# Sandwich-normalised transformer layer with sliding-window attention and gated feed-forward

A Trainium2 kernel in raw Bass, and a series of changes to it. Each change is traced through the code, then its result is given.

Each engine runs its own instruction stream, and counted semaphores order every hand-over between them. The first stage walks four batches: the vector engine normalises `x_in`, the tensor engine transposes it into banks 4 to 7 and projects it in banks 0 to 3, and queries, keys and values go to DRAM scratch. Float32 operands are split into a high and a low part, and three partial products are summed in PSUM. The attention stage runs 32 units per step through lagged phases (`scores`, `exps`, `transpose`, `split`, `weigh`, `take`), with rings of four slots and alternating banks. Output projection, a second normalisation with residual, and the feed-forward loops with a final normalisation and residual complete the layer.

## The inputs

The reference program's inputs, by name, type and shape:

~~~text
L0_attn_x: float32 [4, 512, 512]
L0_attn_wq: float32 [2048, 512]
L0_attn_wk: float32 [512, 512]
L0_attn_wv: float32 [512, 512]
L0_attn_wo: float32 [512, 2048]
L0_attn_q_norm_w: float32 [2048]
L0_attn_k_norm_w: float32 [512]
L0_ffn_gate_w: float32 [1408, 512]
L0_ffn_up_w: float32 [1408, 512]
L0_ffn_down_w: float32 [512, 1408]
L0_ffn_gate_s: float32 [1408]
L0_ffn_up_s: float32 [1408]
L0_ffn_down_s: float32 [512]
~~~

## The kernel

This version passes the check below. Parts that the changes do not touch are left out, as marked.

~~~python
from contextlib import ExitStack
import concourse.bass as bass
import numpy as np
from concourse import mybir
F32 = mybir.dt.float32
F32R = mybir.dt.float32r
F16 = mybir.dt.float16
ACT = mybir.ActivationFunctionType
ALU = mybir.AluOpType
P = 128
B, T, D = 4, 512, 512
H, G, HD = 32, 8, 64
REP = H // G
WINDOW = 256
INTER = 1408
KC = D // P
TT = T // P
QC, KVC = H * HD // P, G * HD // P
WQKV = (H + 2 * G) * HD
NB = WINDOW // P + 1
WIN = NB * P
IC = INTER // P
RMS_EPS, LN_EPS = 1e-6, 1e-5
BIG = 1e30
VSCALE = 1024.0
NGEMM = QC + KVC + TT
NSQ = QC + KVC - 2
TAIL_BANKS = (6, 4)
QK_RING = 4
LATE = 6
WBLOCKS = WQKV // T
WEIGHTS_DUE = (1, 5, 9, 13, QC + 2)
UNITS = 2 * TT * REP
LAG = TT + 1
STEP = 6
START = 2
LAGS = {"split": 3, "scores": 0, "transpose": 2, "exps": 0, "invert_sums": 1, "weigh": 4, "take": 5}
OF_FOUR_HEADS = ("invert_sums", "take")
DRAIN = max(LAGS.values())
RING = 4
PIECE = 3
DMA = 16
RATIO = 2.0 ** (-8.0 / H)
TINY = 1e-30
CONSTANTS = 6
# ... lines 46 to 57 left out
def feed_forward_pieces():
    return [(kind, c, min(PIECE, IC - c)) for c in range(0, IC, PIECE) for kind in ("gate", "up", "down")]
SCHEDULE = projection_schedule()
PIECES = feed_forward_pieces()
# ... lines 62 to 72 left out
def due(n, u):
    for stage, lag in LAGS.items():
        nn, uu = (n, u - lag) if u >= lag else (n - 1, UNITS + u - lag)
        if uu < UNITS and not (isinstance(nn, int) and nn < 0) and (stage not in OF_FOUR_HEADS or uu % REP == REP - 1):
            yield stage, nn, uu
def at_least(eng, sem, value):
    if isinstance(value, int) and value <= 0:
        return
    eng.wait_ge(sem, value)
def part_products(a_hi, a_lo, b_hi, b_lo):
    return ((a_hi, b_hi), (a_lo, b_hi), (a_hi, b_lo))
def window(i):
    first = max(0, i - NB + 1)
    return first, i - first + 1, (first - i + NB - 1) * P
def qk_stores(b, f):
    return DMA * ((QC + KVC) // QK_RING * b + f // QK_RING)
def sandwich_layer(nc, x, wqT, wkT, wvT, woT, q_norm, k_norm, gateT, upT, downT, gate_s, up_s, down_s, out):
# ... lines 90 to 92 left out
    q_scr = nc.dram_tensor("q_scr", [B * H, HD, 2, T], F32, kind="Internal").ap()
    k_scr = nc.dram_tensor("k_scr", [B * G, HD, 2, T], F32, kind="Internal").ap()
    v_scr = nc.dram_tensor("v_scr", [B * G, P, TT, 2 * HD], F16, kind="Internal").ap()
    o_scr = nc.dram_tensor("o_scr", [B * TT, TT, P, 2 * REP * HD], F32, kind="Internal").ap()
    vn_scr = nc.dram_tensor("vn_scr", [P, G * HD], F32, kind="Internal").ap()
    z_scr = nc.dram_tensor("z_scr", [B * TT, P, D], F32, kind="Internal").ap()
    with ExitStack() as ctx:
        def sb(scope, name, shape, dt=F32):
            return scope.enter_context(nc.sbuf_tensor(name, shape, dt))
        def sem(name):
            return ctx.enter_context(nc.semaphore(name))
        def sems(names):
            return [sem(name) for name in names.split()]
        bank = [ctx.enter_context(nc.psum_tensor(f"bank{i}", [P, 512], F32)) for i in range(8)]
# ... lines 107 to 160 left out
        with ExitStack() as s4:
# ... lines 162 to 170 left out
            lo_counts = sb(s4, "lo_counts", [P, len(PIECES)])
            lo_count = sb(s4, "lo_count", [P, 1])
            lo_total = sb(s4, "lo_total", [1, 1])
            silu = sb(s4, "silu", [P, T])
            hid = sb(s4, "hid", [P, T])
            h_hi = sb(s4, "h_hi", [P, 2, T], F32R)
            h_lo = sb(s4, "h_lo", [P, 2, T], F32R)
            for at in range(PIECE, IC, PIECE):
                size = min(PIECE, IC - at)
                gu.append(sb(s4, f"gu{at // PIECE}", [P, 2, KC, 2, size * P], F32R))
                dn.append(sb(s4, f"dn{at // PIECE}", [P, 2, size, D], F32R))
            y_s = sb(s4, "y_s", [P, TT, D])
            z_res = sb(s4, "z_res", [P, TT, D])
        const_ready, x_loaded, norm_loaded, norm_ready, vn_stored = sems(
            "const_ready x_loaded norm_loaded norm_ready vn_stored")
        w_loaded, tile_in = sems("w_loaded0 w_loaded1"), sems("tile_in0 tile_in1 tile_in2 tile_in3")
        w_hi_ready, w_ready, v_squared, v_norm_psum, v_norm_ready, v_inv_ready, v_scaled = sems(
            "w_hi_ready w_ready v_squared v_norm_psum v_norm_ready v_inv_ready v_scaled")
        ln_stats, ln_moments, ln_var, ln_rstd, ln_done = sems("ln_stats ln_moments ln_var ln_rstd ln_done")
        xT_psum, xT_hi_ready, xT_ready, gemm_done = sems("xT_psum xT_hi_ready xT_ready gemm_done")
        raw_ready, sq_ready, acc_ready, ssq_psum, root_ready, inv_ready = sems(
            "raw_ready sq_ready acc_ready ssq_psum root_ready inv_ready")
        scaled, qk_hi_ready, qk_ready, v_hi_ready, v_ready = sems("scaled qk_hi_ready qk_ready v_hi_ready v_ready")
        qk_stored, v_stored = sems("qk_stored0 qk_stored1 qk_stored2 qk_stored3"), sem("v_stored")
        held = sem("held")
        heads_loaded, v_loaded, o_stored, wo_loaded = sems("heads_loaded0 heads_loaded1"), sems("v_loaded0 v_loaded1"), sems("o_stored0 o_stored1 o_stored2 o_stored3"), sem("wo_loaded")
        dist_ready, bias_ready, vn_loaded = sems("dist_ready bias_ready vn_loaded")
        s_psum, u_ready, p_ready, pT_psum, pT_hi_ready, pT_ready, pv_done = sems(
            "s_psum u_ready p_ready pT_psum pT_hi_ready pT_ready pv_done")
        inv_sum_ready, o_raw_ready, o_mid_ready, o_ready = sems(
            "inv_sum_ready o_raw_ready o_mid_ready o_ready")
        wo_hi_ready, wo_ready, tile_loaded, res1_loaded, oT_psum, oT_hi_ready, oT_ready, oT_used = sems(
            "wo_hi_ready wo_ready tile_loaded res1_loaded oT_psum oT_hi_ready oT_ready oT_used")
        y_stats, y_moments, y_var, y_rstd, y_normed, z_ready, z_stored = sems(
            "y_stats y_moments y_var y_rstd y_normed z_ready z_stored")
        lo_ready, lo_counted, lo_summed = sems("lo_ready lo_counted lo_summed")
# ... lines 207 to 209 left out
        zT_psum, zT_hi_ready, zT_ready, gu_psum, silu_ready, hid_ready, h_hi_ready, h_ready = sems(
            "zT_psum zT_hi_ready zT_ready gu_psum silu_ready hid_ready h_hi_ready h_ready")
        down_done, ys_ready, f_stats, f_moments, f_var, f_rstd, f_normed, f_sum, res_loaded, out_stored = sems(
            "down_done ys_ready f_stats f_moments f_var f_rstd f_normed f_sum res_loaded out_stored")
        def piece(j):
            kind, at, size = PIECES[j]
            if kind == "down":
                src = f_stage[:, j % 2, 0:size * D].rearrange("p (c d) -> p c d", c=size)
                return (src, *(dn[at // PIECE][:, part] for part in range(2)))
            src = f_stage[:, j % 2, 0:KC * P * size].rearrange("p (k n) -> p k n", k=KC)
            g = ("gate", "up").index(kind)
            return (src, *(gu[at // PIECE][:, part, :, g] for part in range(2)))
        block = ctx.enter_context(nc.Block())
        def hold(eng):
            eng.sem_inc(held, 1)
        @block.sync
        def _(sp):
            w_src = [wqT[:, T * j:T * j + T] for j in range(H * HD // T)] + [wkT, wvT]
            def load_weights(j):
                at_least(sp, w_ready, j - 1)
                sp.dma_start(w_stage[:, j % 2], w_src[j].rearrange("(k p) n -> p k n", p=P)).then_inc(w_loaded[j % 2], DMA)
            for i in range(TT):
                sp.dma_start(x_in[:, i], x_t[0, :, i]).then_inc(tile_in[i], DMA)
            load_weights(0)
            sp.dma_start(qn_raw[:], q_norm).then_inc(norm_loaded, DMA)
            sp.dma_start(norm_w[:, QC:], k_norm).then_inc(norm_loaded, DMA)
            for j in range(1, WBLOCKS):
                load_weights(j)
            def project(b, last=False):
                if not last:
                    sp.wait_ge(xT_psum, KC * b + KC)
                    sp.dma_start(x_in[:], x_t[bass.ds(b + 1, 1)].rearrange("a p i d -> p (a i) d")).then_inc(x_loaded, DMA)
                for kind, n in SCHEDULE:
                    if kind == "gemm" and n == QC + 1 and isinstance(b, int) and b == 0:
                        sp.wait_ge(v_norm_ready, 1)
                        sp.dma_start(vn_scr, raw[:, QC + KVC - 1]).then_inc(vn_stored, DMA)
                    if kind == "gemm" and n == NGEMM - 1:
                        sp.wait_ge(v_ready, TT * b + TT)
# ... lines 248 to 259 left out
            def store_qk(b, f):
                sp.wait_ge(qk_ready, (QC + KVC) * b + f + 1)
                scr, head = (q_scr, b * H + 2 * f) if f < QC else (k_scr, b * G + 2 * (f - QC))
                sp.dma_start(scr[bass.ds(head, 2)].rearrange("h d t n -> (h d) t n"),
                             qk[:, f % QK_RING].bitcast(F32)).then_inc(qk_stored[f % QK_RING], DMA)
            def stage1_stored(batches):
                for s in range(QK_RING):
                    sp.wait_ge(qk_stored[s], qk_stores(batches, 0))
                sp.wait_ge(v_stored, DMA * batches)
            def load_heads(n, s):
# ... lines 270 to 276 left out
                sp.dma_start(v_st[:, s],
                             v_scr[bass.ds(g, 1)].rearrange("a p i n -> (a p) i n")).then_inc(v_loaded[s], DMA)
            project(0)
            with sp.Fori(1, B - 1) as b:
                project(b)
            project(B - 1, last=True)
            def store_o(n, s, tiles):
                for i in tiles:
                    sp.wait_ge(o_ready, 2 * TT * n + TT * s + i + 1)
                    sp.dma_start(o_scr[bass.ds(n, 1), i, :, s * REP * HD:(s + 1) * REP * HD].rearrange("a p c -> (a p) c"),
                                 o_out[:, i].rearrange("p r d -> p (r d)")).then_inc(o_stored[i], DMA)
            def load_o(b, i):
                at_least(sp, oT_psum, 4 * (TT * b + i))
                sp.dma_start(o_in[:], o_scr[bass.ds(b * TT, TT), bass.ds(i, 1)].rearrange("g a p c -> p (g a) c")).then_inc(tile_loaded, DMA)
            def load_residual(t):
                at_least(sp, z_ready, t)
                sp.dma_start(x_res[:], x_flat[bass.ds(t, 1)].rearrange("a p d -> (a p) d")).then_inc(res1_loaded, DMA)
            def store_z(t):
                sp.wait_ge(z_ready, t + 1)
                sp.dma_start(z_scr[bass.ds(t, 1)].rearrange("a p d -> (a p) d"), z_out[:]).then_inc(z_stored, DMA)
            def load_wo(group):
                at_least(sp, wo_ready, TT * group)
                hold(sp)
                sp.dma_start(wo_stage[:], woT.rearrange("(g c p) d -> g p c d", g=QC // TT, p=P)[bass.ds(group, 1)]
                             .rearrange("a p c d -> p (a c) d")).then_inc(wo_loaded, DMA)
            def attend(n, tile=None, wo=False):
                load_heads(n, 0)
                store_o(n - 1, 0, [TT - 1])
# ... lines 305 to 322 left out
            sp.dma_start(v_norm[:, 0:G].rearrange("p g d -> p (g d)"), vn_scr).then_inc(vn_loaded, DMA)
            sp.dma_start(v_norm[:, G:G + 2].rearrange("p g d -> p (g d)"), vn_scr[:, 0:2 * HD]).then_inc(vn_loaded, DMA)
            for f in range(LATE, QC + KVC):
                store_qk(B - 1, f)
# ... lines 327 to 344 left out
            def load_z(tile, m, done):
                sp.dma_start(tile[:], z_scr[bass.ds(TT * m, TT)].rearrange("i p d -> p i d")).then_inc(done, DMA)
# ... lines 347 to 372 left out
            for j in range(3, len(PIECES)):
                load_piece(j)
            def feed_forward(m, last=False):
                if not last:
                    sp.wait_ge(zT_psum, KC * m + KC)
                    load_z(z_in, m + 1, z_loaded)
                at_least(sp, f_sum, TT * m)
                load_z(z_res, m, res_loaded)
                sp.wait_ge(f_sum, TT * m + TT)
                sp.dma_start(out_t[bass.ds(m, 1)].rearrange("a p i d -> p (a i) d"), y_s[:]).then_inc(out_stored, DMA)
# ... lines 383 to 388 left out
        def _(pool):
            nc.gpsimd.memset(ident[:], 0.0).then_inc(const_ready, 1)
            nc.gpsimd.memset(ones[:], 1.0).then_inc(const_ready, 1)
            nc.gpsimd.memset(minus_half[:], -0.5).then_inc(const_ready, 1)
# ... lines 393 to 397 left out
            def inverse_root(count, var_ready, value, done):
                pool.wait_ge(var_ready, value)
                nc.gpsimd.tensor_tensor(out=rstd[:, 0:count], in0=var_eps[:, 0:count], in1=minus_half[:, 0:count],
                                        op=ALU.pow).then_inc(done, 1)
            inverse_root(TT, ln_var, 1, ln_rstd)
            nc.gpsimd.iota(dist[:], pattern=[[-1, WIN]], base=WINDOW, channel_multiplier=1,
                           allow_small_or_imprecise_dtypes=True).then_inc(dist_ready, 1)
            for h in range(H + 4 * REP):
                nc.gpsimd.memset(slopes[:, h:h + 1], float(np.float32(RATIO ** (h % H)))).then_inc(dist_ready, 1)
# ... lines 407 to 415 left out
            def make_bias(n, q, s):
                at_least(pool, u_ready, UNITS * (n - 1) + UNITS // 2 * (s + 1))
                hold(pool)
                nc.gpsimd.tensor_tensor(out=bias[:, s], in0=dist[:].unsqueeze(1).broadcast_to([P, REP, WIN]),
                                        in1=slopes[:, bass.ds(2 * REP * q + REP * s, REP)].unsqueeze(2).broadcast_to([P, REP, WIN]),
                                        op=ALU.mult).then_inc(bias_ready, 1)
# ... lines 422 to 444 left out
            def add_residual(t):
                pool.wait_ge(y_normed, t + 1)
                pool.wait_ge(res1_loaded, DMA * (t + 1))
                at_least(pool, z_stored, DMA * t)
                nc.gpsimd.tensor_tensor(out=z_out[:], in0=y_n[:], in1=x_res[:], op=ALU.add).then_inc(z_ready, 1)
            def attend(n, q, tile=None, wo=False):
                for i in range(TT // 2, TT):
                    finish_o(n - 1, q - 1, 1, i)
# ... lines 453 to 492 left out
            nc.gpsimd.tensor_reduce(lo_total[:], lo_count[:], mybir.AxisListType.C, ALU.add).then_inc(lo_summed, 1)
            def feed_forward(m, last=False):
                if not last:
                    inverse_root(TT, z_var, m + 2, z_rstd)
                inverse_root(TT, f_var, m + 1, f_rstd)
                pool.wait_ge(res_loaded, DMA * (m + 1))
                for i in range(TT):
                    pool.wait_ge(f_normed, TT * m + i + 1)
                    nc.gpsimd.tensor_tensor(out=y_s[:, i], in0=y_s[:, i], in1=z_res[:, i], op=ALU.add).then_inc(f_sum, 1)
# ... lines 502 to 505 left out
        def _(act):
            act.wait_ge(const_ready, CONSTANTS)
            nc.scalar.activation(warm[:], ones[:, 0:1], ACT.Sqrt)
            def round_xT(b):
                at_least(act, gemm_done, NGEMM * b)
                for kc in range(KC):
                    act.wait_ge(xT_psum, KC * b + kc + 1)
                    nc.scalar.activation(xT_hi[:, kc], bank[4 + kc][:], ACT.Copy).then_inc(xT_hi_ready, 1)
            def norm(b, f):
                if f:
                    round_raw(b, f - 1)
                if f == QC + KVC - 1:
                    round_raw(b, f)
            def round_weights(j):
                act.wait_ge(w_loaded[j % 2], DMA * (j // 2 + 1))
                if j == WBLOCKS - 1:
                    act.wait_ge(v_scaled, 1)
                nc.scalar.activation(w_hi[:, j], w_stage[:, j % 2], ACT.Copy).then_inc(w_hi_ready, 1)
            def square_v():
                act.wait_ge(w_loaded[1], DMA * WBLOCKS // 2)
                for kc in range(KC):
                    nc.scalar.activation(raw[:, QC + kc], w_stage[:, 1, kc], ACT.Square).then_inc(v_squared, 1)
            def norm_of_v():
                act.wait_ge(v_norm_psum, 1)
                nc.scalar.activation(raw[:, QC + KVC - 1], bank[7][:], ACT.Sqrt, scale=VSCALE ** -2,
                                     bias=eps_tiny[:]).then_inc(v_norm_ready, 1)
            def round_raw(b, f):
                act.wait_ge(scaled, (QC + KVC) * b + f + 1)
                at_least(act, qk_stored[f % QK_RING], qk_stores(b, f))
                nc.scalar.activation(qk[:, f % QK_RING, 0], raw[:, f], ACT.Copy).then_inc(qk_hi_ready, 1)
            def project(b, last=False):
                first = isinstance(b, int) and b == 0
                for kind, n in SCHEDULE:
# ... lines 539 to 595 left out
            def round_pT(n, u):
                A, w = UNITS * n + u, P * window(u // REP % TT)[1]
                act.wait_ge(pT_psum, A + 1)
                at_least(act, pv_done, A - RING + 1)
                nc.scalar.activation(pT_hi[:, u % RING, 0:w], bank[2 + u % 2][:, 0:w], ACT.Copy).then_inc(pT_hi_ready, 1)
            def round_oT(t, m, banks=(6,)):
                act.wait_ge(oT_psum, 4 * t + m + 1)
                at_least(act, oT_used, 4 * t + m - 1)
                nc.scalar.activation(oT_hi[:, m % 2].rearrange("p c n -> p (c n)"), bank[banks[m % len(banks)]][:], ACT.Copy).then_inc(oT_hi_ready, 1)
            def unit_work(n, u):
                for stage, nn, uu in due(n, u):
                    work = {"transpose": round_pT, "exps": exps}.get(stage)
                    if work:
                        work(nn, uu)
            def attend(n, tile=None):
                for u in range(UNITS):
                    unit_work(n, u)
                    if isinstance(n, int) and n == 0 and u + LATE < QC + KVC:
                        norm(B - 1, u + LATE)
                    m, at = divmod(u - START - 1, STEP)
                    if tile is not None and m in range(4) and at == 0:
                        round_oT(tile, m)
# ... lines 618 to 620 left out
            def finish_tile(t):
                for m in range(4):
                    round_oT(t, m, TAIL_BANKS)
            def round_zT(m):
                for kc in range(KC):
                    act.wait_ge(zT_psum, KC * m + kc + 1)
                    nc.scalar.activation(zT_hi[:, kc], bank[kc][:], ACT.Copy).then_inc(zT_hi_ready, 1)
            def round_piece(j):
                src, hi, _ = piece(j)
                act.wait_ge(f_loaded[j % 2], DMA * (j // 2 + 1))
                nc.scalar.activation(hi, src, ACT.Copy).then_inc(f_hi_ready, 1)
            for k in range(LAG):
                finish_tile(B * TT - LAG + k)
# ... lines 634 to 640 left out
            def feed_forward(m, last=False):
                for c in range(IC):
                    C = IC * m + c
# ... lines 644 to 656 left out
            with act.Fori(1, B - 1) as m:
                feed_forward(m)
            feed_forward(B - 1, last=True)
        @block.vector
        def _(dve):
            def layer_stats(k, loaded, value, tiles, stats_ready, moments_ready, var_ready):
                count = len(tiles)
                dve.wait_ge(loaded, value)
                for i, tile in enumerate(tiles):
                    nc.vector.bn_stats(stats[:, i], tile).then_inc(stats_ready, 1)
                for i in range(count):
                    dve.wait_ge(stats_ready, count * k + i + 1)
                    hold(dve)
                    nc.vector.bn_aggr(moments[:, i], stats[:, i]).then_inc(moments_ready, 1)
                dve.wait_ge(moments_ready, count * k + count)
                nc.vector.tensor_scalar_add(var_eps[:, 0:count], moments[:, 0:count, 1], LN_EPS).then_inc(var_ready, 1)
            def first_stats():
                for i in range(TT):
                    dve.wait_ge(tile_in[i], DMA)
                    nc.vector.bn_stats(stats[:, i], x_in[:, i]).then_inc(ln_stats, 1)
                    if i:
                        dve.wait_ge(ln_stats, i)
                        nc.vector.bn_aggr(moments[:, i - 1], stats[:, i - 1]).then_inc(ln_moments, 1)
                dve.wait_ge(ln_stats, TT)
                nc.vector.bn_aggr(moments[:, TT - 1], stats[:, TT - 1]).then_inc(ln_moments, 1)
                dve.wait_ge(ln_moments, TT)
                nc.vector.tensor_scalar_add(var_eps[:], moments[:, :, 1], LN_EPS).then_inc(ln_var, 1)
            def layer_norm(k, dst, src, i, rstd_ready, normed):
                dve.wait_ge(rstd_ready, k + 1)
                nc.vector.tensor_scalar(dst, src, moments[:, i, 0:1], rstd[:, i:i + 1], ALU.subtract, ALU.mult).then_inc(normed, 1)
            def stats_x(b):
                layer_stats(b, x_loaded, DMA * b, [x_in[:, i] for i in range(TT)], ln_stats, ln_moments, ln_var)
            def norm_x(b):
                for i in range(TT):
                    layer_norm(b, x_in[:, i], x_in[:, i], i, ln_rstd, ln_done)
            def split_xT(b):
                for kc in range(KC):
                    dve.wait_ge(xT_hi_ready, KC * b + kc + 1)
                    nc.vector.tensor_tensor(xT_lo[:, kc], bank[4 + kc][:], xT_hi[:, kc].bitcast(F32), ALU.subtract).then_inc(xT_ready, 1)
            def split_weights(j):
                dve.wait_ge(w_hi_ready, j + 1)
                nc.vector.tensor_tensor(w_lo[:, j], w_stage[:, j % 2], w_hi[:, j].bitcast(F32), ALU.subtract).then_inc(w_ready, 1)
            def scale_v():
                dve.wait_ge(w_loaded[1], DMA * WBLOCKS // 2)
                dve.wait_ge(v_norm_ready, 1)
                nc.vector.reciprocal(inv_rms[:, 1], raw[:, QC + KVC - 1]).then_inc(v_inv_ready, 1)
                dve.wait_ge(v_inv_ready, 1)
                nc.vector.tensor_tensor(w_stage[:, 1], w_stage[:, 1], inv_rms[:, 1:2].broadcast_to([P, KC, T]), ALU.mult).then_inc(v_scaled, 1)
            def split_raw(b, f):
                dve.wait_ge(qk_hi_ready, (QC + KVC) * b + f + 1)
                nc.vector.tensor_tensor(qk[:, f % QK_RING, 1], raw[:, f], qk[:, f % QK_RING, 0].bitcast(F32), ALU.subtract).then_inc(qk_ready, 1)
            def norm(b, f):
                dve.wait_ge(inv_ready, 2 * b + f // QC + 1)
                nc.vector.scalar_tensor_tensor(raw[:, f], raw[:, f], norm_w[:, f:f + 1], inv_rms[:, f // QC],
                                               ALU.mult, ALU.mult).then_inc(scaled, 1)
                if f:
                    split_raw(b, f - 1)
                if f == QC + KVC - 1:
                    split_raw(b, f)
            def project(b, last=False):
                first = isinstance(b, int) and b == 0
                for kind, n in SCHEDULE:
# ... lines 719 to 726 left out
                    elif n < QC + KVC:
                        if first and n == QC + 1:
                            scale_v()
                        if first and n in WEIGHTS_DUE:
                            split_weights(WEIGHTS_DUE.index(n) + 1)
                        if not last and n == QC - 4:
                            stats_x(b + 1)
                        if n not in (0, QC):
                            m = n - 1 - n // QC
                            dve.wait_ge(sq_ready, (QC + KVC) * b + n + 1)
                            at_least(dve, acc_ready, NSQ * b + m)
                            nc.vector.tensor_tensor(sum_sq[:, n // QC], sum_sq[:, n // QC], square[:, m % 2], ALU.add).then_inc(acc_ready, 1)
                    else:
                        if n == QC + KVC and not last:
                            norm_x(b + 1)
                        if n == NGEMM - 1 and not last:
                            split_xT(b + 1)
                        dve.wait_ge(v_hi_ready, TT * b + n - QC - KVC + 1)
                        i = n - QC - KVC
                        nc.vector.tensor_tensor(v_out[:, :, i, 1], bank[n % 4][:].rearrange("p (g d) -> p g d", g=G), v_out[:, :, i, 0],
                                                ALU.subtract).then_inc(v_ready, 1)
            first_stats()
            norm_x(0)
            split_weights(0)
            dve.wait_ge(norm_loaded, 2 * DMA)
            nc.vector.tensor_scalar_mul(norm_w[:, 0:QC], qn_raw[:], -HD ** -0.5).then_inc(norm_ready, 1)
            split_xT(0)
            dve.wait_ge(norm_ready, 1)
            project(0)
            with dve.Fori(1, B - 1) as b:
                project(b)
            project(B - 1, last=True)
            def add_bias(n, u):
                A, i = UNITS * n + u, u // REP % TT
                _, tiles, at = window(i)
                w = P * tiles
                if u % (UNITS // 2) == 0:
                    dve.wait_ge(bias_ready, 2 * n + 2 * u // UNITS + 1)
                dve.wait_ge(s_psum, A + 1)
                at_least(dve, p_ready, A - RING + 1)
                hold(dve)
                nc.vector.tensor_tensor_reduce(out=u_sb[:, u % RING, 0:w], in0=bank[u % 2][:, 0:w],
                                               in1=bias[:, 2 * u // UNITS, u % REP, at:at + w], scale=1.0, scalar=BIG,
                                               op0=ALU.add, op1=ALU.min, accum_out=low[:, u % RING:u % RING + 1]).then_inc(u_ready, 1)
            def split_pT(n, u):
                w = P * window(u // REP % TT)[1]
                dve.wait_ge(pT_hi_ready, UNITS * n + u + 1)
                nc.vector.tensor_tensor(pT_lo[:, u % RING, 0:w], bank[2 + u % 2][:, 0:w], pT_hi[:, u % RING, 0:w],
                                        ALU.subtract).then_inc(pT_ready, 1)
            def invert_sums(n, u):
                a = 2 * TT * n + u // REP
                dve.wait_ge(p_ready, UNITS * n + u + 1)
                at_least(dve, o_mid_ready, a - 1)
                nc.vector.reciprocal(inv_sum[:, u // REP % 2], p_sum[:, u // REP % TT]).then_inc(inv_sum_ready, 1)
            def take_values(n, u):
                a = 2 * TT * n + u // REP
                dve.wait_ge(pv_done, UNITS * n + u + 1)
                at_least(dve, o_mid_ready, a - 1)
                nc.vector.tensor_copy(o_raw[:, u // REP % 2].rearrange("p r d -> p (r d)"),
                                      bank[4 + u // REP % 2][:, 0:REP * HD]).then_inc(o_raw_ready, 1)
            def split_oT(t, m, banks=(6,)):
                dve.wait_ge(oT_hi_ready, 4 * t + m + 1)
                nc.vector.tensor_tensor(oT_lo[:, m % 2].rearrange("p c n -> p (c n)"), bank[banks[m % len(banks)]][:],
                                        oT_hi[:, m % 2].rearrange("p c n -> p (c n)").bitcast(F32), ALU.subtract).then_inc(oT_ready, 1)
            def stats_y(t, acc):
                layer_stats(t, oT_used, 4 * t + 4, [acc[:]], y_stats, y_moments, y_var)
            def norm_y(t, acc):
                at_least(dve, z_ready, t)
                layer_norm(t, y_n[:], acc[:], 0, y_rstd, y_normed)
            def unit_work(n, u):
                for stage, nn, uu in due(n, u):
                    work = {"scores": add_bias, "split": split_pT, "invert_sums": invert_sums, "take": take_values}.get(stage)
                    if work:
                        work(nn, uu)
# ... lines 801 to 815 left out
            def stats_z(m):
                layer_stats(m, z_loaded, DMA * (m + 1), [z_in[:, i] for i in range(TT)], z_stats, z_moments, z_var)
            def norm_z(m):
                for i in range(TT):
                    layer_norm(m, z_in[:, i], z_in[:, i], i, z_rstd, z_normed)
            def split_zT(m):
                for kc in range(KC):
                    dve.wait_ge(zT_hi_ready, KC * m + kc + 1)
                    nc.vector.tensor_tensor(zT_lo[:, kc], bank[kc][:], zT_hi[:, kc].bitcast(F32), ALU.subtract).then_inc(zT_ready, 1)
            def split_piece(j):
                src, hi, lo = piece(j)
                dve.wait_ge(f_hi_ready, j + 1)
                nc.vector.tensor_tensor(lo, src, hi.bitcast(F32), ALU.subtract).then_inc(lo_ready, 1)
                dve.wait_ge(lo_ready, j + 1)
                nc.vector.tensor_scalar(src, lo.bitcast(F32), 0.0, 0.0, ALU.not_equal, ALU.add,
                                        accum_out=lo_counts[:, j:j + 1]).then_inc(f_ready, 1)
                if j == len(PIECES) - 1:
                    dve.wait_ge(f_ready, j + 1)
                    nc.vector.tensor_reduce(lo_count[:], lo_counts[:], mybir.AxisListType.X, ALU.add).then_inc(lo_counted, 1)
# ... lines 835 to 852 left out
            def feed_forward(m, last=False):
                first = isinstance(m, int) and m == 0
                for c in range(IC):
                    C = IC * m + c
# ... lines 857 to 872 left out
                at_least(dve, out_stored, DMA * m)
                for i in range(TT):
                    nc.vector.tensor_tensor(y_s[:, i], bank[4 + i][:], down_sc[:], ALU.mult).then_inc(ys_ready, 1)
                layer_stats(m, ys_ready, TT * (m + 1), [y_s[:, i] for i in range(TT)], f_stats, f_moments, f_var)
                for i in range(TT):
                    layer_norm(m, y_s[:, i], y_s[:, i], i, f_rstd, f_normed)
            dve.wait_ge(scales_loaded, 3 * DMA)
            feed_forward(0)
            with dve.Fori(1, B - 1) as m:
                feed_forward(m)
            feed_forward(B - 1, last=True)
        @block.tensor
        def _(pe):
            pe.wait_ge(const_ready, CONSTANTS)
            def transpose_x(b):
                if isinstance(b, int) and b == 0:
                    for i in range(TT):
                        pe.wait_ge(ln_done, i + 1)
                        for kc in range(KC):
                            mm = nc.tensor.transpose(bank[4 + kc][:, P * i:P * i + P], x_in[:, i, P * kc:P * kc + P], ident[:])
                            if i == TT - 1:
                                mm.then_inc(xT_psum, 1)
                    return
                pe.wait_ge(ln_done, TT * b + TT)
                at_least(pe, root_ready, 2 * b)
                for kc in range(KC):
                    for i in range(TT):
                        last = nc.tensor.transpose(bank[4 + kc][:, P * i:P * i + P], x_in[:, i, P * kc:P * kc + P], ident[:])
                    last.then_inc(xT_psum, 1)
            def sum_squares(b, n):
                pe.wait_ge(acc_ready, NSQ * b + (NSQ if n else QC - 1))
                pe.wait_ge(sq_ready, (QC + KVC) * b + (QC + KVC if n else QC))
                at_least(pe, root_ready, 2 * (b - 1) + n + 1)
                if n and isinstance(b, int) and b == 0:
                    pe.wait_ge(v_norm_ready, 1)
                nc.tensor.matmul(bank[6 + n][:], ones[:], sum_sq[:, n], start=True, stop=True).then_inc(ssq_psum, 1)
            def project(b, last=False):
                first = isinstance(b, int) and b == 0
                for n in range(NGEMM):
                    if first and n == QC:
                        for kc in range(KC):
                            pe.wait_ge(v_squared, kc + 1)
                            mm = nc.tensor.matmul(bank[7][:], ones[:], raw[:, QC + kc], start=(kc == 0), stop=(kc == KC - 1))
                        mm.then_inc(v_norm_psum, 1)
                    if first and n % 4 == 0:
                        pe.wait_ge(w_ready, n // 4 + 1)
# ... lines 919 to 924 left out
                    for kc in range(KC):
# ... lines 926 to 934 left out
                        for k, (lhs, rhs) in enumerate(parts):
                            mm = nc.tensor.matmul(bank[n % 4][:], lhs, rhs, start=(kc == 0 and k == 0), stop=(kc == KC - 1 and k == 2))
                    mm.then_inc(gemm_done, 1)
                    if n == QC + 1:
                        sum_squares(b, 0)
# ... lines 940 to 946 left out
            def scores(n, u):
                A, s, i, r = UNITS * n + u, 2 * u // UNITS, u // REP % TT, u % REP
                key, tiles, _ = window(i)
                w = P * tiles
                if u % (UNITS // 2) == 0:
                    pe.wait_ge(heads_loaded[s], 3 * DMA * (n + 1))
                at_least(pe, u_ready, A - 1)
                for part in range(2):
                    mm = nc.tensor.matmul(bank[u % 2][:, 0:w], q_st[:, s, r, P * i:P * i + P],
                                          k_st[:, s, part, P * key:P * key + w], start=(part == 0), stop=(part == 1))
                mm.then_inc(s_psum, 1)
            def transpose_p(n, u):
                A, tiles = UNITS * n + u, window(u // REP % TT)[1]
                pe.wait_ge(p_ready, A + 1)
                at_least(pe, pT_ready, A - 1)
                for j in range(tiles):
                    mm = nc.tensor.transpose(bank[2 + u % 2][:, P * j:P * j + P], p_sb[:, u % RING, P * j:P * j + P], ident[:])
                mm.then_inc(pT_psum, 1)
            def weigh_values(n, u):
                A, s, r, ring = UNITS * n + u, 2 * u // UNITS, u % REP, u % RING
                key, tiles, _ = window(u // REP % TT)
                acc = bank[4 + u // REP % 2][:, HD * r:HD * r + HD]
                pe.wait_ge(pT_ready, A + 1)
                if u % (UNITS // 2) == 0:
                    pe.wait_ge(v_loaded[s], DMA * (n + 1))
                if r == 0:
                    at_least(pe, o_raw_ready, 2 * TT * n + u // REP - 1)
                for j in range(tiles):
                    hi, lo = pT_hi[:, ring, P * j:P * j + P], pT_lo[:, ring, P * j:P * j + P]
                    v_hi, v_lo = v_st[:, s, key + j, 0:HD], v_st[:, s, key + j, HD:2 * HD]
                    nc.tensor.matmul(acc, hi, v_hi, start=(j == 0), stop=False, skip_group_check=True)
                    nc.tensor.matmul(acc, hi, v_lo, start=False, stop=False, skip_group_check=True)
                    mm = nc.tensor.matmul(acc, lo, v_hi, start=False, stop=(j == tiles - 1), skip_group_check=True)
                mm.then_inc(pv_done, 1)
            def transpose_o(t, m, banks=(6,)):
                if m == 0:
                    pe.wait_ge(tile_loaded, DMA * (t + 1))
                at_least(pe, oT_ready, 4 * t + m + 1 - len(banks))
                for c in range(4):
                    mm = nc.tensor.transpose(bank[banks[m % len(banks)]][:, P * c:P * c + P], o_in[:, m, P * c:P * c + P], ident[:])
                mm.then_inc(oT_psum, 1)
            def project_o(t, m, products, acc):
                for j in products:
                    if j == 0:
                        pe.wait_ge(oT_ready, 4 * t + m + 1)
                    c, k = divmod(j, 3)
                    chunk = 4 * m + c
                    lhs, rhs = part_products(oT_hi[:, m % 2, c], oT_lo[:, m % 2, c], wo_hi[:, chunk], wo_lo[:, chunk])[k]
                    mm = nc.tensor.matmul(acc[:], lhs, rhs, start=(chunk == 0 and k == 0), stop=(chunk == QC - 1 and k == 2))
                    if j == 11:
                        mm.then_inc(oT_used, 1)
            def unit_work(n, u):
                for stage, nn, uu in due(n, u):
                    work = {"scores": scores, "transpose": transpose_p, "weigh": weigh_values}.get(stage)
                    if work:
                        work(nn, uu)
# ... lines 1003 to 1018 left out
            for u in range(UNITS, UNITS + DRAIN):
                unit_work(B * TT - 1, u)
            def finish_tile(t, acc):
                transpose_o(t, 0, TAIL_BANKS)
                at_least(pe, y_normed, t - 1)
                for m in range(4):
                    if m < 3:
                        transpose_o(t, m + 1, TAIL_BANKS)
                    project_o(t, m, range(12), acc)
            pe.wait_ge(o_raw_ready, 2 * TT * B * TT)
            def transpose_z(m):
                pe.wait_ge(z_normed, TT * m + TT)
                for kc in range(KC):
                    at_least(pe, hid_ready, IC * m if kc < 2 else IC * m - 1)
                    for i in range(TT):
                        mm = nc.tensor.transpose(bank[kc][:, P * i:P * i + P], z_in[:, i, P * kc:P * kc + P], ident[:])
                    mm.then_inc(zT_psum, 1)
            finish_tile(B * TT - LAG, bank[5])
            transpose_z(0)
# ... lines 1038 to 1040 left out
            def products(lhs, rhs, exact):
                return [p for k, p in enumerate(part_products(*lhs, *rhs)) if k != {"lhs": 1, "rhs": 2}.get(exact)]
            def accumulate(acc, products, first, last):
                for k, (lhs, rhs) in enumerate(products):
                    mm = nc.tensor.matmul(acc, lhs, rhs, start=(first and k == 0), stop=(last and k == len(products) - 1))
                return mm
            def gate_and_up(m, c, exact):
                C = IC * m + c
                for g in range(2):
                    if c:
                        at_least(pe, hid_ready, C - 1)
                    for kc in range(KC):
# ... lines 1053 to 1055 left out
                        mm = accumulate(bank[2 * (c % 2) + g][:], products(w, (zT_hi[:, kc], zT_lo[:, kc]), "lhs" if exact else None),
                                        kc == 0, kc == KC - 1)
                    mm.then_inc(gu_psum, 1)
            def down(m, c, exact):
                if isinstance(m, int) and m == 0 and c % PIECE == 0:
# ... lines 1061 to 1064 left out
                for i in range(TT):
# ... lines 1066 to 1069 left out
                    mm = accumulate(bank[4 + i][:], products(h, w, "rhs" if exact else None), c == 0, c == IC - 1)
                mm.then_inc(down_done, 1)
            def feed_forward(m, last=False, exact=False):
                for c in range(IC):
                    if isinstance(m, int) and m == 0 and c % PIECE == 0:
# ... lines 1075 to 1084 left out
            lo_used = pe.value_load(lo_total[:].bitcast(mybir.dt.int32))
            def feed_forward_either(m, last=False):
                with pe.If(lo_used == 0):
                    feed_forward(m, last, exact=True)
                with pe.Else():
                    feed_forward(m, last)
                hold(pe)
# ... lines 1092 to 1094 left out
def kernel(L0_attn_x, L0_attn_wq, L0_attn_wk, L0_attn_wv, L0_attn_wo, L0_attn_q_norm_w, L0_attn_k_norm_w,
# ... lines 1096 to 1098 left out
    def columns(a):
        return a.reshape(-1, P).T
# ... lines 1101 to 1108 left out
    args = {name: nc.dram_tensor(name, a.shape, mybir.dt.from_np(a.dtype), kind="ExternalInput").ap() for name, a in arrays.items()}
    out = nc.dram_tensor("out", (B, T, D), F32, kind="ExternalOutput").ap()
# ... lines 1111 to 1114 left out
~~~

## The check

Each version is built for the chip and then run in the instruction-level simulator with its race detector on. The run must end, and the outputs must be finite and agree with the reference within bounds. A version can fail by a data race (a PSUM bank conflict among them), a semaphore race, a deadlock, NaN or inf, wrong values, a read of memory that it has not written, or a refusal by the build. The simulator fills memory that was never written with NaN and refuses most reads of bytes that still belong to an earlier tile.

## Change 1, to the kernel above

~~~diff
--- before.py
+++ after.py
@@ -183,7 +183,7 @@
             z_res = sb(s4, "z_res", [P, TT, D])
         const_ready, x_loaded, norm_loaded, norm_ready, vn_stored = sems(
             "const_ready x_loaded norm_loaded norm_ready vn_stored")
-        w_loaded, tile_in = sems("w_loaded0 w_loaded1"), sems("tile_in0 tile_in1 tile_in2 tile_in3")
+        w_loaded = sems("w_loaded0 w_loaded1")
         w_hi_ready, w_ready, v_squared, v_norm_psum, v_norm_ready, v_inv_ready, v_scaled = sems(
             "w_hi_ready w_ready v_squared v_norm_psum v_norm_ready v_inv_ready v_scaled")
         ln_stats, ln_moments, ln_var, ln_rstd, ln_done = sems("ln_stats ln_moments ln_var ln_rstd ln_done")
@@ -229,7 +229,7 @@
                 at_least(sp, w_ready, j - 1)
                 sp.dma_start(w_stage[:, j % 2], w_src[j].rearrange("(k p) n -> p k n", p=P)).then_inc(w_loaded[j % 2], DMA)
             for i in range(TT):
-                sp.dma_start(x_in[:, i], x_t[0, :, i]).then_inc(tile_in[i], DMA)
+                sp.dma_start(x_in[:, i], x_t[0, :, i]).then_inc(x_loaded, DMA)
             load_weights(0)
             sp.dma_start(qn_raw[:], q_norm).then_inc(norm_loaded, DMA)
             sp.dma_start(norm_w[:, QC:], k_norm).then_inc(norm_loaded, DMA)
@@ -672,7 +672,7 @@
                 nc.vector.tensor_scalar_add(var_eps[:, 0:count], moments[:, 0:count, 1], LN_EPS).then_inc(var_ready, 1)
             def first_stats():
                 for i in range(TT):
-                    dve.wait_ge(tile_in[i], DMA)
+                    dve.wait_ge(x_loaded, DMA * (i + 1))
                     nc.vector.bn_stats(stats[:, i], x_in[:, i]).then_inc(ln_stats, 1)
                     if i:
                         dve.wait_ge(ln_stats, i)
~~~

The four loads of the first batch's `x_in` tiles now signal `x_loaded` instead of their own `tile_in` semaphores, and `first_stats` waits for `x_loaded` in steps of `DMA`. Two things are to be checked: whether each value `first_stats` waits for implies that tile `i` has landed, and whether the `DMA * b` in `stats_x` is reached only once batch `b` is in `x_in`.

SP issues the four loads of `x_in[:, i]` one after another with no wait between them, and each adds 16 to `x_loaded`, so all four can be in flight and the total is 64. `first_stats` waits for 16, 32, 48 and 64.

The Trainium skill, "DMA: Bandwidth & Descriptors", explains that the 16 of a DMA are single increments from up to 16 engines that finish independently, and that two DMAs in flight on one semaphore can fill each other's count. Four engine completions from each of the four tiles already make 16, while twelve engines of tile 0 are still moving data. `dve.wait_ge(x_loaded, DMA * (i + 1))` at `i == 0` then passes and `bn_stats` reads `x_in[:, 0]` incomplete. Only the last value, 64, implies its tile.

`DMA * b` in `stats_x` is a second fault. For `b == 1` it asks for 16 when the count already stands at 64, and batch 1 brings it to 80. The vector queue reaches `first_stats` before `project(0)`, so the ambiguous wait there is met first.

Verdict: it fails with a semaphore race.

Result: the version failed with a semaphore race.

~~~text
SemaphoreRace: DVE (I-5112) waits for semaphore $101 x_loaded >= 16, which can be met by SP (I-52) (incremented it to 16) and also by SP (I-55) (incremented it to 64): on hardware the wait may pass after either.
~~~

## Change 2, to the kernel above

~~~diff
--- before.py
+++ after.py
@@ -183,7 +183,7 @@
             z_res = sb(s4, "z_res", [P, TT, D])
         const_ready, x_loaded, norm_loaded, norm_ready, vn_stored = sems(
             "const_ready x_loaded norm_loaded norm_ready vn_stored")
-        w_loaded, tile_in = sems("w_loaded0 w_loaded1"), sems("tile_in0 tile_in1 tile_in2 tile_in3")
+        w_loaded = sems("w_loaded0 w_loaded1")
         w_hi_ready, w_ready, v_squared, v_norm_psum, v_norm_ready, v_inv_ready, v_scaled = sems(
             "w_hi_ready w_ready v_squared v_norm_psum v_norm_ready v_inv_ready v_scaled")
         ln_stats, ln_moments, ln_var, ln_rstd, ln_done = sems("ln_stats ln_moments ln_var ln_rstd ln_done")
@@ -228,8 +228,7 @@
             def load_weights(j):
                 at_least(sp, w_ready, j - 1)
                 sp.dma_start(w_stage[:, j % 2], w_src[j].rearrange("(k p) n -> p k n", p=P)).then_inc(w_loaded[j % 2], DMA)
-            for i in range(TT):
-                sp.dma_start(x_in[:, i], x_t[0, :, i]).then_inc(tile_in[i], DMA)
+            sp.dma_start(x_in[:], x_t[0]).then_inc(x_loaded, DMA)
             load_weights(0)
             sp.dma_start(qn_raw[:], q_norm).then_inc(norm_loaded, DMA)
             sp.dma_start(norm_w[:, QC:], k_norm).then_inc(norm_loaded, DMA)
@@ -670,22 +669,11 @@
                     nc.vector.bn_aggr(moments[:, i], stats[:, i]).then_inc(moments_ready, 1)
                 dve.wait_ge(moments_ready, count * k + count)
                 nc.vector.tensor_scalar_add(var_eps[:, 0:count], moments[:, 0:count, 1], LN_EPS).then_inc(var_ready, 1)
-            def first_stats():
-                for i in range(TT):
-                    dve.wait_ge(tile_in[i], DMA)
-                    nc.vector.bn_stats(stats[:, i], x_in[:, i]).then_inc(ln_stats, 1)
-                    if i:
-                        dve.wait_ge(ln_stats, i)
-                        nc.vector.bn_aggr(moments[:, i - 1], stats[:, i - 1]).then_inc(ln_moments, 1)
-                dve.wait_ge(ln_stats, TT)
-                nc.vector.bn_aggr(moments[:, TT - 1], stats[:, TT - 1]).then_inc(ln_moments, 1)
-                dve.wait_ge(ln_moments, TT)
-                nc.vector.tensor_scalar_add(var_eps[:], moments[:, :, 1], LN_EPS).then_inc(ln_var, 1)
             def layer_norm(k, dst, src, i, rstd_ready, normed):
                 dve.wait_ge(rstd_ready, k + 1)
                 nc.vector.tensor_scalar(dst, src, moments[:, i, 0:1], rstd[:, i:i + 1], ALU.subtract, ALU.mult).then_inc(normed, 1)
             def stats_x(b):
-                layer_stats(b, x_loaded, DMA * b, [x_in[:, i] for i in range(TT)], ln_stats, ln_moments, ln_var)
+                layer_stats(b, x_loaded, DMA * (b + 1), [x_in[:, i] for i in range(TT)], ln_stats, ln_moments, ln_var)
             def norm_x(b):
                 for i in range(TT):
                     layer_norm(b, x_in[:, i], x_in[:, i], i, ln_rstd, ln_done)
@@ -745,9 +733,9 @@
                         i = n - QC - KVC
                         nc.vector.tensor_tensor(v_out[:, :, i, 1], bank[n % 4][:].rearrange("p (g d) -> p g d", g=G), v_out[:, :, i, 0],
                                                 ALU.subtract).then_inc(v_ready, 1)
-            first_stats()
+            stats_x(0)
+            split_weights(0)
             norm_x(0)
-            split_weights(0)
             dve.wait_ge(norm_loaded, 2 * DMA)
             nc.vector.tensor_scalar_mul(norm_w[:, 0:QC], qn_raw[:], -HD ** -0.5).then_inc(norm_ready, 1)
             split_xT(0)
@@ -885,14 +873,6 @@
         def _(pe):
             pe.wait_ge(const_ready, CONSTANTS)
             def transpose_x(b):
-                if isinstance(b, int) and b == 0:
-                    for i in range(TT):
-                        pe.wait_ge(ln_done, i + 1)
-                        for kc in range(KC):
-                            mm = nc.tensor.transpose(bank[4 + kc][:, P * i:P * i + P], x_in[:, i, P * kc:P * kc + P], ident[:])
-                            if i == TT - 1:
-                                mm.then_inc(xT_psum, 1)
-                    return
                 pe.wait_ge(ln_done, TT * b + TT)
                 at_least(pe, root_ready, 2 * b)
                 for kc in range(KC):
@@ -965,18 +945,15 @@
             def weigh_values(n, u):
                 A, s, r, ring = UNITS * n + u, 2 * u // UNITS, u % REP, u % RING
                 key, tiles, _ = window(u // REP % TT)
-                acc = bank[4 + u // REP % 2][:, HD * r:HD * r + HD]
+                acc = bank[4 + u // REP % 2][:, 2 * HD * r:2 * HD * r + 2 * HD]
                 pe.wait_ge(pT_ready, A + 1)
-                if u % (UNITS // 2) == 0:
-                    pe.wait_ge(v_loaded[s], DMA * (n + 1))
                 if r == 0:
                     at_least(pe, o_raw_ready, 2 * TT * n + u // REP - 1)
                 for j in range(tiles):
-                    hi, lo = pT_hi[:, ring, P * j:P * j + P], pT_lo[:, ring, P * j:P * j + P]
-                    v_hi, v_lo = v_st[:, s, key + j, 0:HD], v_st[:, s, key + j, HD:2 * HD]
-                    nc.tensor.matmul(acc, hi, v_hi, start=(j == 0), stop=False, skip_group_check=True)
-                    nc.tensor.matmul(acc, hi, v_lo, start=False, stop=False, skip_group_check=True)
-                    mm = nc.tensor.matmul(acc, lo, v_hi, start=False, stop=(j == tiles - 1), skip_group_check=True)
+                    nc.tensor.matmul(acc, pT_hi[:, ring, P * j:P * j + P], v_st[:, s, key + j],
+                                     start=(j == 0), stop=False, skip_group_check=True)
+                    mm = nc.tensor.matmul(acc[:, 0:HD], pT_lo[:, ring, P * j:P * j + P], v_st[:, s, key + j, 0:HD],
+                                          start=False, stop=(j == tiles - 1), skip_group_check=True)
                 mm.then_inc(pv_done, 1)
             def transpose_o(t, m, banks=(6,)):
                 if m == 0:
~~~

The first `x_in` load becomes one DMA with plain statistics and transposes, and `weigh_values` multiplies `pT_hi` by both halves of `v_st` at once into `2 * HD` columns per head, without its `v_loaded` wait. Two things are to be checked: whether every read of `v_st` is still ordered after its load, and whether `take_values` collects each head's full sum from the columns now written.

`v_st[:, s]` is written by the DMA in `load_heads` that ends in `.then_inc(v_loaded[s], DMA)`, once per `n` and `s`. The tensor engine reads it in `weigh_values`. Take `n == 1`, `u == 0`: the slot is 0, and its second load brings `v_loaded[0]` to 32. The waits left in `weigh_values` are `pT_ready` at 33 and `o_raw_ready` at 7. The first counts `split_pT`, the second counts `take_values`; both are vector work on probabilities and sums. `scores` waits on `heads_loaded[s]`, a different semaphore, and the Trainium skill, "DMA: Bandwidth & Descriptors", says that completion is not FIFO per issuing engine. The first matmul into `bank[4]` can therefore read `v_st[:, 0]` while that load is still writing it: a data race.

The columns hold a second fault. Each head now fills 128 columns, four heads 512, yet `take_values` copies `0:REP * HD`, which is 256. It takes head 0's main sum, head 0's `v_lo` sum, and the same pair for head 1. Those wrong values show only when the outputs are compared; the unordered read comes during the run.

Verdict: it fails with a data race.

Result: the version failed with a data race.

~~~text
RaceCondition: Single-core race (core 0)
READ(v_st) without proper synchronization with prior op WRITE(v_st) that updates v_loaded0 to 32, but this READ only waited on v_loaded0 >= 16. The prior op is SDMA packets on HWDGE queue of SP (qSPDynamicHW) engines 0,1,2,3,4,5,6,7,8,9,10,11,12,13,14,15 (#113 on engine 0).
Prior Instruction I-446 :  SP DMACopy out=[dt.float16@v_st_set:[[1024, 128], [1, 512]], R64[SP_bcreg0_lo:SP_bcreg0_hi]] in=[dt.float16@v_scr_set:R[SP_tmp_444][[512, 128], [1, 512]], R64[SP_bcreg0_lo:SP_bcreg0_hi]] queue=qSPDynamicHW mode=Copy oob_is_err=True cce_op=AluOpType.bypass single_packet=False ant_dge_precooked=True  update:S[v_loaded0]+=16
[cut]
~~~

## Change 3, to the kernel above

~~~diff
--- before.py
+++ after.py
@@ -885,14 +885,6 @@
         def _(pe):
             pe.wait_ge(const_ready, CONSTANTS)
             def transpose_x(b):
-                if isinstance(b, int) and b == 0:
-                    for i in range(TT):
-                        pe.wait_ge(ln_done, i + 1)
-                        for kc in range(KC):
-                            mm = nc.tensor.transpose(bank[4 + kc][:, P * i:P * i + P], x_in[:, i, P * kc:P * kc + P], ident[:])
-                            if i == TT - 1:
-                                mm.then_inc(xT_psum, 1)
-                    return
                 pe.wait_ge(ln_done, TT * b + TT)
                 at_least(pe, root_ready, 2 * b)
                 for kc in range(KC):
~~~

The special branch of `transpose_x` for the first batch is removed, so that batch is also transposed chunk by chunk after all of its tiles are normalised. Two things are to be checked: whether the `ln_done` and `root_ready` waits at `b == 0` are satisfiable and cover every tile read, and whether each `xT_psum` increment follows all four transposes into the bank that `round_xT` then reads.

`norm_x(0)` calls `layer_norm` for `i` from 0 to 3, and each in-place `tensor_scalar` on `x_in[:, i]` adds 1 to `ln_done`. The general path waits for `TT * 0 + TT` = 4, which is all four increments, so every tile is normalised before the first transpose reads it. `norm_x(0)` itself waits on `ln_rstd`, which comes from Pool's `inverse_root(TT, ln_var, 1, ln_rstd)` after `first_stats`; that chain uses no tensor-engine signal. `at_least(pe, root_ready, 2 * b)` receives 0 and returns without a wait.

With `kc` outermost, the transposes for `i` from 0 to 3 fill columns 0 to 511 of `bank[4 + kc]`, and `last` is the one at `i == 3`. The Trainium skill, "TensorE: Matmul & The Clock Gate", states that matmuls complete in program order, so increment `kc + 1` of `xT_psum` follows all four transposes into that bank. `round_xT(0)` waits for exactly `kc + 1` before it reads the bank, while the tensor engine has moved to another bank. SP's reload of `x_in` waits for 4, which follows the sixteenth transpose.

Verdict: it passes the check.

Result: the version passed the check.
